# A change to a kernel

A Trainium2 kernel in raw Bass. Each change is traced through the code before it is run; then its result is given, and at the end why.

## The inputs

From the reference program:

~~~python
kernel_name = 'mk_macaron_d1_jaxref_r8_ac6f80'
~~~

The reference program's inputs, by name, type and shape:

~~~text
L0_attn_qkv: float32 [4, 1024, 128]
L0_attn_Wq: float32 [128, 128]
L0_attn_bq: float32 [128]
L0_attn_Wk: float32 [128, 32]
L0_attn_bk: float32 [32]
L0_attn_Wv: float32 [128, 32]
L0_attn_bv: float32 [32]
L0_attn_Wo: float32 [128, 128]
L0_attn_bo: float32 [128]
L0_attn_slopes: float32 [16]
L0_ffn_gate_w: float32 [8, 128]
L0_ffn_lb_bias: float32 [8]
L0_ffn_expert_gate_w: float32 [8, 64, 128]
L0_ffn_expert_up_w: float32 [8, 64, 128]
L0_ffn_expert_down_w: float32 [8, 128, 64]
L0_ffn_shared_gate_w: float32 [128, 128]
L0_ffn_shared_up_w: float32 [128, 128]
L0_ffn_shared_down_w: float32 [128, 128]
~~~

## The kernel

This version passes the check below. Parts that the changes do not touch are left out, as marked.

~~~python
from collections import namedtuple
from contextlib import ExitStack
import concourse.bass as bass
from concourse import mybir
F32 = mybir.dt.float32
BF16 = mybir.dt.bfloat16
ALU = mybir.AluOpType
ACT = mybir.ActivationFunctionType
AX = mybir.AxisListType
P = 128
BATCH, SEQ, DM = 4, 1024, 128
TILES = BATCH * SEQ // P
GT = 4
GN = GT * P
GROUPS = TILES // GT
HEADS, KVH, DH = 16, 4, 8
HPG = HEADS // KVH
UNITS = BATCH * KVH
EXPERTS, INTER = 8, 64
HT = (EXPERTS * INTER + 2 * INTER) // P
MT = EXPERTS * INTER // P
EPS = 1e-5
LOWEST = -3e38
QSCALE = float(DH) ** -0.5
BIAS_ROWS = 9
RUNS = [(0, 3), (1, 2), (2, 1)]
PARTS = sum(n for _, n in RUNS)
PRODS = DH * PARTS
K1 = BIAS_ROWS + PRODS
K2 = K1 + 2
RG = 64
SLOTS = 2
assert K2 <= RG and HPG == 2 * SLOTS
LOADS = 6
STORES = len(RUNS) + PARTS
HEAD_ORDER = (0, 2, 1, 3)
HALF = 512
QT = HALF // P
STEPS = [(j, kt) for j in range(2) for kt in range(QT * (j + 1))]
NSTEP = len(STEPS)
NEXP = NSTEP * SLOTS
def pass1_pieces():
    pairs = range(0, HPG, SLOTS)
    out = [(1, h, 2, 0, 2 * P, True) for h in pairs]
    out += [(t, h, 1, 0, P * (t + 1), True) for t in (2, 3) for h in HEAD_ORDER]
    out += [(0, h, 4, 0, P, True) for h in pairs]
    out += [(QT, h, 1, 0, HALF, False) for h in HEAD_ORDER]
    out += [(QT + 1, h, 2, HALF, 2 * P, True) for h in pairs]
    out += [(QT + 1, h, 1, 0, HALF, False) for h in HEAD_ORDER]
    for t in (2, 3):
        out += [(QT + t, h, 1, HALF, P * (t + 1), True) for h in HEAD_ORDER]
        out += [(QT + t, h, 1, 0, HALF, False) for h in HEAD_ORDER]
    return out
PIECES = pass1_pieces()
NP1 = len(PIECES)
FIRST_HALF = sum(t < QT for t, *_ in PIECES)
SECOND_STACK = PIECES.index((0, 0, 4, 0, P, True))
PER_STEP = [(2, 1, 0, 0), (0, 1, 1, 0), (0, 2, 2, 1), (0, 2, 0, 0), (0, 3, 0, 0), (0, 2, 0, 1),
            (0, 3, 1, 1), (1, 0, 2, 1), (0, 2, 0, 1), (0, 2, 0, 0), (1, 0, 2, 0), (2, 1, 0, 0)]
assert sum(map(sum, PER_STEP)) == NP1 and len(PER_STEP) == NSTEP
def part(s, k):
    start = sum(map(sum, PER_STEP[:s])) + sum(PER_STEP[s][:k])
    return range(start, start + PER_STEP[s][k])
RING, SBANK, OBANK = 3, 3, 7
LAG, PR_BUFS = 2, 5
BO_PARTS = 8
TILE_ORDER = [(c, i) for c in range(GROUPS) for i in (MT, *range(MT))]
FRONT = (0, 1, 2, 2, 2, 2, 2, 2)
FRONT_END = sum(FRONT)
SEL_AT, TOPS_AT = FRONT_END + 7, FRONT_END + 10
SLOPES_AT = 3
MASK_BUFS, MASK_PARTS = 3, MT
AHEAD = 6
def front_tiles(c):
    return range(sum(FRONT[:c]), sum(FRONT[:c + 1]))
EARLY = [(0, 0), (0, 0), (0, 0), (0, 2), (2, 1), (2, 1), (2, 1), (2, 1)]
assert len(EARLY) == GROUPS
def early(c, k):
    start = sum(map(sum, EARLY[:c])) + sum(EARLY[c][:k])
    return range(start, start + EARLY[c][k])
EARLY_END = sum(map(sum, EARLY))
TAIL = (3, 4)
LAST_SPLIT = EARLY_END + sum(TAIL) + 3
assert FIRST_HALF <= early(GROUPS - 1, 1).start and LAST_SPLIT < NP1
W1_STEP = 0
EV1_STEP = 3
EV0_STEP = QT + LAG
OT1_STEP = 4
OT0_STEP = 6
W0_STEP = 5
FFN_SEMS = ("ve", "rs", "xn", "T", "xA", "gl", "lg", "sig", "sel", "mT", "mk", "md", "hm", "G", "U", "sg", "h", "tot", "tops",
            "wds", "Y", "x", "ch_up", "ch_down", "ve2", "rs2", "xn2", "Tb", "xTb", "Q", "K", "V", "qf",
            "kf", "pq", "pk", "v", "dw0", "dw1", "out")
FfnSems = namedtuple("FfnSems", FFN_SEMS)
def after(eng, sem, value):
    if value > 0:
        eng.wait_ge(sem, value)
class Chain:
    def __init__(self, eng, sem):
        self.eng, self.sem = eng, sem
        self.base, self.n = 0, 0
    def at(self, base):
        self.base, self.n = base, 0
    def link(self, ins):
        self.n += 1
        ins.then_inc(self.sem, 1)
        self.eng.wait_ge(self.sem, self.base + self.n)
class Ring:
    def __init__(self):
        self.emptied = []
    def take(self, sem, value):
        n = len(self.emptied)
        self.emptied.append((sem, value))
        return n % RING, n
def over_groups(body):
    for c in range(GROUPS):
        body(c, c % 2, c == 0, c == GROUPS - 1)
def over_units(body):
    for i in range(UNITS):
        body(i, i % 2, i == 0, i == UNITS - 1)
def macaron(nc, dram, out):
    ctx = ExitStack()
    with ctx:
        def sb(name, shape, dt=F32):
            return ctx.enter_context(nc.sbuf_tensor(name, shape, dt))
        def sem(name):
            return ctx.enter_context(nc.semaphore(name))
        ps = ctx.enter_context(nc.psum_tensor("ps", [P, 8, 512], F32))
        q_scr = nc.dram_tensor("q_scr", [BATCH, HEADS * DH, PARTS, SEQ], BF16, kind="Internal").ap()
        k_scr = nc.dram_tensor("k_scr", [BATCH, KVH * DH, PARTS, SEQ], BF16, kind="Internal").ap()
        sel_scr = nc.dram_tensor("sel_scr", [EXPERTS, TILES * P], BF16, kind="Internal").ap()
        bias_scr = nc.dram_tensor("bias_scr", [HEADS, BIAS_ROWS, SEQ], BF16, kind="Internal").ap()
# ... lines 133 to 200 left out
        expert_mask = (mask_first, mask_second, mask_last)
        assert len(expert_mask) == MASK_BUFS
        pr = h_all[:, 0:PR_BUFS, 0:HPG, :]
        masked = h_all[:, 0:2, HPG, :].bitcast(BF16)
        SW = TILES * EXPERTS
# ... lines 206 to 227 left out
        s_dve = sem("s_dve")
        s_kz = sem("s_kz")
        s_ks0 = sem("s_ks0")
        s_mask = [sem("s_mask_first"), sem("s_mask_second"), sem("s_mask_last")]
        def ffn_sems(n):
            return FfnSems(*[sem(f"f{n}_{name}") for name in FFN_SEMS])
        f1, f2 = ffn_sems(1), ffn_sems(2)
        a_ld = [[sem("a_ld_first_even"), sem("a_ld_first_odd")], [sem("a_ld_second_even"), sem("a_ld_second_odd")]]
# ... lines 236 to 249 left out
        def xt(c):
            return x[:, bass.ds(c * GT, GT), :]
        def bank(b):
            return ps[:, b, :]
        def y_bank(qkv, par):
            return 7 - par if qkv else par
        @block.sync
        def _(sp):
            xd = dram["x"].rearrange("(c t p) f -> c p t f", t=GT, p=P)
            def load(names, s):
                for dst, name in names:
                    sp.dma_start(dst[tuple(slice(None) for _ in dst.shape)], dram[name]).then_inc(s, 16)
# ... lines 262 to 268 left out
            def store_choice(f):
                sp.wait_ge(f.mk, 1)
                rows = sel_scr.rearrange("e (a t p) -> a t e p", a=2, p=P)
                for a in range(2):
                    sp.dma_start(rows[a], selT[:, a, :]).then_inc(f.md, 16)
                sp.wait_ge(f.md, 16 * 2)
            def load_mask(f, c):
                after(sp, f.hm, MASK_PARTS * (c - MASK_BUFS + 1))
                rows = sel_scr.rearrange("(m k) n -> k m n", k=2)
                for k in range(2):
                    src = rows[k, None, :, c * GN:c * GN + GN].broadcast_to([INTER, MT, GN])
                    sp.dma_start(expert_mask[c % MASK_BUFS][k * INTER:k * INTER + INTER], src)\
                        .then_inc(s_mask[c % MASK_BUFS], 16)
            sp.wait_ge(s_bst, 1)
            sp.dma_start(bias_scr[:, 0:2, :], bias_st[:, 0, None, :].broadcast_to([HEADS, 2, SEQ])).then_inc(s_bdma, 16)
            sp.dma_start(bias_scr[:, 2:5, :], bias_st[:, 1:4, :]).then_inc(s_bdma, 16)
            for n in range(2):
                sp.dma_start(bias_scr[:, 5 + 2 * n:7 + 2 * n, :],
                             bias_st[:, 4 + n, None, :].broadcast_to([HEADS, 2, SEQ])).then_inc(s_bdma, 16)
            sp.wait_ge(s_bdma, 16 * 4)
            def store_parts(c, b, half):
                sp.wait_ge(f1.pq, c + 1)
                sp.wait_ge(f1.pk, c + 1)
                par = half
                n = slice(half * GN, half * GN + GN)
                dw = f1.dw1 if half else f1.dw0
                r = 0
                for part, products in RUNS:
                    sp.dma_start(q_scr[b, :, r:r + products, n],
                                 qp[:, par, part, None, :].broadcast_to([P, products, GN])).then_inc(dw, 16)
                    for m in range(products):
                        sp.dma_start(k_scr[b, :, r + m, n].rearrange("k (t n) -> t k n", t=GT), kp[:, par, m])\
                            .then_inc(dw, 16)
                    r += products
            def load_stack(i, par, g, half):
                s = a_ld[half][par]
                n = slice(half * HALF, half * HALF + HALF)
                for r in range(2):
                    at, h0 = RG * r, SLOTS * r
                    sp.dma_start(qs[at:at + BIAS_ROWS, par, half, :, :],
                                 bias_scr[HPG * g + h0:HPG * g + h0 + SLOTS, :, n].rearrange("h r n -> r h n"))\
                        .then_inc(s, 16)
                    sp.dma_start(ks[at + BIAS_ROWS:at + K1, par, n], k_units[i, :, n]).then_inc(s, 16)
                    sp.dma_start(qs[at + BIAS_ROWS:at + K1, par, half, :, :],
                                 q_units[i, h0:h0 + SLOTS, :, n].rearrange("h m n -> m h n")).then_inc(s, 16)
            def load_maxima(i, par, j):
                sp.wait_ge(a_wc, 2 * i + j + 1)
                for r in range(2):
                    w = HPG * QT
                    sp.dma_start(qs[RG * r + K1:RG * r + K2, par, j, :, :],
                                 wt[w * r:w * r + w, j, :])\
                        .then_inc(a_wd[j], 16)
            sp.wait_ge(s_kz, 1)
            sp.wait_ge(s_ks0, 4)
            store_choice(f1)
            for c in range(GROUPS):
                load_mask(f1, c)
            store_parts(0, 0, 0)
            sp.wait_ge(f1.dw0, 16 * STORES)
            load_stack(0, 0, 0, 0)
            store_parts(1, 0, 1)
            sp.wait_ge(f1.dw1, 16 * STORES)
            load_stack(0, 0, 0, 1)
            for half in range(2):
                load_stack(1, 1, 1, half)
            for c in range(2, GROUPS - 1):
                store_parts(c, c // 2, c % 2)
            load_maxima(0, 0, 0)
            store_parts(GROUPS - 1, BATCH - 1, 1)
            sp.wait_ge(f1.dw0, 16 * STORES * BATCH)
            sp.wait_ge(f1.dw1, 16 * STORES * BATCH)
            def reload(i, g):
                sp.wait_ge(a_ex, NEXP * (i - 2) + SLOTS * 2 * QT)
                load_stack(i, g % 2, g, 0)
                sp.wait_ge(a_ex, NEXP * (i - 1))
                load_stack(i, g % 2, g, 1)
            def unit_loads(i, par, first, last):
                load_maxima(i, par, 1)
                if not last:
                    load_maxima(i + 1, 1 - par, 0)
                if i + 2 < UNITS:
                    reload(i + 2, (i + 2) % KVH)
            over_units(unit_loads)
            store_choice(f2)
            for c in range(GROUPS - 2):
                load_mask(f2, c)
            od = out.rearrange("(c t p) f -> c p t f", t=GT, p=P)
            for c in range(GROUPS):
                if c < 2:
                    load_mask(f2, GROUPS - 2 + c)
                sp.wait_ge(f2.x, c + 1)
                sp.dma_start(od[c], xt(c)).then_inc(f2.out, 16)
            sp.wait_ge(f2.out, 16 * GROUPS)
        @block.gpsimd
        def _(pool):
            pool.memset(mhalf[:, :], -0.5)
            pool.memset(ones[:, :], 1.0)
# ... lines 366 to 369 left out
            def clear_keys():
                pool.wait_ge(s_init, 2)
                pool.memset(ks[:, :, :], 1.0).then_inc(s_kz, 1)
                pool.wait_ge(s_kz, 1)
            def rsqrt(c, par, ve_sem, xn_sem, rs_sem):
                pool.wait_ge(ve_sem, c + 1)
                after(pool, xn_sem, c - 1)
                pool.tensor_tensor(rstd[:, par, :], ve[:, par, :], mhalf[:, :], ALU.pow).then_inc(rs_sem, 1)
                pool.wait_ge(rs_sem, c + 1)
            def mask_hidden(f, n, c):
                b = c % MASK_BUFS
                uses = n * len(range(b, GROUPS, MASK_BUFS)) + c // MASK_BUFS + 1
                w = MT // MASK_PARTS
                for part in range(MASK_PARTS):
                    tiles = slice(w * part, w * part + w)
                    pool.wait_ge(f.h, HT * c + 1 + w * part + w)
                    if part == 0:
                        pool.wait_ge(s_mask[b], 32 * uses)
                    pool.tensor_tensor(h_all[:, c, tiles, :], h_all[:, c, tiles, :], expert_mask[b][:, tiles, :],
                                       ALU.mult).then_inc(f.hm, 1)
            over_groups(lambda c, par, first, last: rsqrt(c, par, f1.ve, f1.xn, f1.rs))
            clear_keys()
            pool.wait_ge(f1.xn, GROUPS)
            for c in range(AHEAD):
                mask_hidden(f1, 0, c)
            for c in range(GROUPS):
                rsqrt(c, c % 2, f1.ve2, f1.xn2, f1.rs2)
                if AHEAD + c < GROUPS:
                    mask_hidden(f1, 0, AHEAD + c)
            pool.wait_ge(s_late, 16 * len(late_loads))
            pool.wait_ge(f1.rs2, GROUPS)
            pool.wait_ge(f1.xn2, GROUPS)
            def add_bo(n):
                w = TILES // BO_PARTS
                t = slice(n * w, n * w + w)
                pool.tensor_tensor(x[:, t, :], x[:, t, :], bo[:, None, :].broadcast_to([P, w, P]), ALU.add)\
                    .then_inc(o_bo, 1)
            def load_v(i, par):
                after(pool, a_pv, NSTEP * (i - 1))
                pool.tensor_copy(vb[:, par, :, 0:DH], v_all[:, i, :, :]).then_inc(a_vb, 1)
            def values_and_bo(i, par, first, last):
                if not last:
                    load_v(i + 1, 1 - par)
                if i < BO_PARTS:
                    add_bo(i)
# ... lines 415 to 417 left out
            pool.wait_ge(o_bo, BO_PARTS)
            over_groups(lambda c, par, first, last: rsqrt(c, par, f2.ve, f2.xn, f2.rs))
            for c in range(GROUPS):
                mask_hidden(f2, 1, c)
        @block.scalar
        def _(act):
# ... lines 424 to 426 left out
            def constants():
                act.wait_ge(s_init, 2)
                act.wait_ge(s_const, 16 * len(const_loads))
                act.activation(cb[:, :, :], c128[:, 0:7 * P].rearrange("p (a n) -> p a n", n=P), copy).then_inc(s_cb, 1)
                act.activation(mask_w[:, HALF - P:HALF], c128[:, 7 * P:8 * P], copy).then_inc(s_cb, 1)
            def stack_constants():
                act.wait_ge(s_late, 16 * len(late_loads))
                act.activation(bqs[:, :], bq[:, :], copy, scale=QSCALE).then_inc(s_cb, 1)
                act.wait_ge(s_kz, 1)
                for r in range(2):
                    rows = slice(RG * r, RG * r + BIAS_ROWS)
                    for par in range(2):
                        act.activation(ks[rows, par, :], krows[rows, :], copy).then_inc(s_ks0, 1)
                act.wait_ge(s_cb, 3)
            def ffn_up(f, load_constants):
                def silu(k, b):
                    act.wait_ge(f.G, k + 1)
                    after(act, f.h, k - 1)
                    act.activation(sg[:, b, :], bank(3 + b), ACT.Silu).then_inc(f.sg, 1)
                def front(c, par, first, last):
                    act.wait_ge(f.T, c + 1)
                    act.activation(xnT_all[:, c, :], bank(7 * par), copy).then_inc(f.xA, 1)
                    for k in front_tiles(c):
                        silu(k, k % 2)
                    if load_constants and c == GROUPS - 2:
                        constants()
                over_groups(front)
                act.wait_ge(f.lg, GROUPS)
                act.activation(sc, lg, ACT.Sigmoid).then_inc(f.sig, 1)
                for k in range(FRONT_END, len(TILE_ORDER)):
                    if k == SEL_AT:
                        act.wait_ge(f.mT, 1)
# ... lines 459 to 461 left out
            def ffn_down(f, qkv):
                def xn_T(c, par):
                    act.wait_ge(f.Tb, c + 1)
                    after(act, f.K, c - 1)
                    act.activation(xnT[:, par, :], bank(3), copy).then_inc(f.xTb, 1)
                def qk(c, par):
                    act.wait_ge(f.Q, c + 1)
                    after(act, f.pq, c)
                    after(act, f.dw1 if par else f.dw0, 8 * STORES * (c - par))
                    act.activation(qp[:, par, 0, :], bank(5), ACT.Identity, bias=bqs[:, 0:1], scale=QSCALE)
                    act.activation(qf[:, :], bank(5), ACT.Identity, bias=bqs[:, 0:1], scale=QSCALE)\
                       .then_inc(f.qf, 1)
                    act.wait_ge(f.K, c + 1)
                    after(act, f.pk, c)
                    act.activation(kp[:, par, 0, :], ps[:, 4, P:2 * P], ACT.Identity, bias=bk[:, 0:1])
                    act.activation(kf[:, :], ps[:, 4, P:2 * P], ACT.Identity, bias=bk[:, 0:1]).then_inc(f.kf, 1)
                def body(c, par, first, last):
                    xn_T(c, par)
                    qk(c, par)
                if qkv:
                    over_groups(body)
            def out_evac(i, j):
                act.wait_ge(a_pv, NSTEP * i + (QT if j == 0 else NSTEP))
                after(act, a_on, 2 * i + j - 1)
                act.activation(osb[:, j, :], bank(OBANK), copy).then_inc(a_ov, 1)
            def attention():
                def body(i, par, first, last):
                    for s, (j, kt) in enumerate(STEPS):
                        lo = max(0, kt - QT * j) * P
                        after(act, a_pv, NSTEP * i + s - PR_BUFS + 1)
                        for p in range(SLOTS):
                            m = SLOTS * s + p
                            act.wait_ge(a_sc, NEXP * i + m + 1)
                            b = SBANK + 2 * p
                            act.activation(pr[:, (NSTEP * i + s) % PR_BUFS, p:HPG:SLOTS, lo:HALF], ps[:, b:b + 2, lo:HALF], ACT.Exp)\
                               .then_inc(a_ex, 1)
                            if p == 0 and s == EV1_STEP and not first:
                                out_evac(i - 1, 1)
                            if p == 0 and s == EV0_STEP:
                                out_evac(i, 0)
                over_units(body)
                out_evac(UNITS - 1, 1)
            def out_proj():
                def body(c, par, first, last):
                    act.wait_ge(o_T, c + 1)
                    after(act, o_y, c - 1)
                    act.activation(yT[:, par, :], bank(par), copy).then_inc(o_aT, 1)
                over_groups(body)
# ... lines 510 to 517 left out
        def _(dve):
            V = ALU
            def slope_parts():
                ch = Chain(dve, s_dve)
                dve.wait_ge(s_const, 16 * len(const_loads))
                for part in range(3):
                    ch.link(dve.tensor_copy(sparts[:, part:part + 1], slope[:, part:part + 1]))
                    ch.link(dve.tensor_copy(slope[:, 4 + part:5 + part], sparts[:, part:part + 1]))
                    if part < 2:
                        ch.link(dve.tensor_tensor(slope[:, part + 1:part + 2], slope[:, part:part + 1],
                                                  sparts[:, part:part + 1], V.subtract))
                ch.link(dve.tensor_scalar(slope[:, 3:4], slope[:, 0:1], -1.0, None, V.mult))
                return ch
# ... lines 531 to 550 left out
            def ln_stats(c, par, ch, s_ve):
                dve.memset(idle[:, 0:1], 0.0)
                for t in range(GT):
                    ins = dve.bn_stats(stats[:, par, t, :], x[:, c * GT + t, :])
                ch.link(ins)
                dve.memset(idle[:, 1:2], 0.0)
                for t in range(GT):
                    ins = dve.bn_aggr(mv[:, par, t, :], stats[:, par, t, :])
                ch.link(ins)
                dve.tensor_scalar(ve[:, par, :], mv[:, par, :, 1], EPS, None, V.add).then_inc(s_ve, 1)
            def ln_apply(c, par, s_rs, s_T, s_xn):
                after(dve, s_T, c)
                dve.wait_ge(s_rs, c + 1)
                for t in range(GT):
                    ins = dve.tensor_scalar(xn[:, t, :], x[:, c * GT + t, :], mv[:, par, t, 0:1],
                                            rstd[:, par, t:t + 1], V.subtract, V.mult)
                ins.then_inc(s_xn, 1)
            def ffn_up(f, first_ffn):
                ch = Chain(dve, f.ch_up)
                LN_LINKS, TOP_LINKS = 2, 17
                def hidden(k):
                    b = k % 2
                    dve.wait_ge(f.U, k + 1)
                    dve.wait_ge(f.sg, k + 1)
                    dve.tensor_tensor(h_all[:, TILE_ORDER[k][0], TILE_ORDER[k][1], :], bank(5 + b), sg[:, b, :], V.mult)\
                       .then_inc(f.h, 1)
                def statistics(c, par):
                    ch.at(LN_LINKS * c)
                    if first_ffn:
                        dve.wait_ge(s_x[c], 16)
                    ln_stats(c, par, ch, f.ve)
                def finish(c, par):
                    dve.wait_ge(f.gl, c + 1)
                    if first_ffn and c == 0:
                        dve.wait_ge(s_small, 16 * len(small_loads))
                    dve.tensor_tensor(lg[:, bass.ds(c * GT, GT), :],
                                      ps[:, 1 + par, 0:GT * EXPERTS].rearrange("p (t e) -> p t e", t=GT),
                                      lb[:, None, :].broadcast_to([P, GT, EXPERTS]), V.add).then_inc(f.lg, 1)
                def front(c, par, first, last):
                    if not last:
                        statistics(c + 1, 1 - par)
# ... lines 592 to 604 left out
                def wide(a):
                    return a[:, :, None].broadcast_to([P, TILES, EXPERTS])
                def choose():
                    later = iter(range(FRONT_END, len(TILE_ORDER)))
                    def tile_between():
                        hidden(next(later))
# ... lines 611 to 640 left out
                    ch.link(dve.tensor_tensor(routed[:, :, 0, :], wt, s2, V.add))
                    assert ch.n == TOP_LINKS, ch.n
                    dve.tensor_reduce(tot[:, :, :], routed[:, :, :, :].rearrange("p t w e -> p w e t"), AX.X, V.add)\
                       .then_inc(f.tot, 1)
                    return next(later)
                def scale_down():
                    dve.wait_ge(f.tops, 1)
                    dve.wait_ge(s_late, 16 * len(late_loads))
                    t2 = ps[:, 1, 0:2 * EXPERTS].rearrange("p (w e) -> p w e", w=2)
                    ch.link(dve.tensor_scalar(wmean[:, 1, :], t2[:, 1, :], 1.0, None, V.max))
# ... lines 651 to 666 left out
                finish(GROUPS - 1, 1)
                ch.at(LN_LINKS * GROUPS)
                start = choose()
                assert SEL_AT < start < TOPS_AT
                for k in range(start, len(TILE_ORDER)):
                    hidden(k)
                    if k == TOPS_AT:
                        scale_down()
            def ffn_down(f, qkv):
                ch = Chain(dve, f.ch_down)
                LN_LINKS, SPLIT_LINKS = 2, 2
                LINKS = LN_LINKS + SPLIT_LINKS
                def split(c, par):
                    dve.wait_ge(f.qf, c + 1)
                    dve.tensor_tensor(qres, qf[:, :], qp[:, par, 0, :], V.subtract)
                    dve.wait_ge(f.kf, c + 1)
                    ch.link(dve.tensor_tensor(kres, kf[:, :], kp[:, par, 0, :], V.subtract))
                    dve.tensor_copy(qp[:, par, 1, :], qres)
                    ch.link(dve.tensor_copy(kp[:, par, 1, :], kres))
                    dve.tensor_tensor(qp[:, par, 2, :], qres, qp[:, par, 1, :], V.subtract).then_inc(f.pq, 1)
                    dve.tensor_tensor(kp[:, par, 2, :], kres, kp[:, par, 1, :], V.subtract).then_inc(f.pk, 1)
                def values(c, b, half):
                    dve.wait_ge(f.V, c + 1)
                    dve.wait_ge(f.kf, c + 1)
                    vin = ps[:, 4, 0:GT * KVH * DH].rearrange("p (t g d) -> p g t d", t=GT, g=KVH)
                    bias = bv.rearrange("p (g d) -> p g d", g=KVH)[:, :, None, :].broadcast_to([P, KVH, GT, DH])
                    dve.tensor_tensor(v_all[:, KVH * b:KVH * b + KVH, GT * half:GT * half + GT, :], vin, bias, V.add)\
                       .then_inc(f.v, 1)
                def body(c, par, first, last):
                    dve.wait_ge(f.Y, c + 1)
                    y = bank(y_bank(qkv, par)).rearrange("p (t f) -> p t f", t=GT)
                    dve.tensor_tensor(xt(c), xt(c), y, V.add).then_inc(f.x, 1)
                    if qkv:
                        ch.at(0 if first else LINKS * c - SPLIT_LINKS)
                        dve.wait_ge(f.x, c + 1)
                        ln_stats(c, par, ch, f.ve2)
                        early_maxima(early(c, 0))
                        ln_apply(c, par, f.rs2, f.Tb, f.xn2)
                        if not first:
                            split(c - 1, 1 - par)
                            values(c - 1, (c - 1) // 2, 1 - par)
                        early_maxima(early(c, 1))
                def last_split():
                    ch.at(LINKS * GROUPS - SPLIT_LINKS)
                    split(GROUPS - 1, 1)
                over_groups(body)
                if qkv:
                    rows_out(0, 0, 0)
                    early_maxima(range(EARLY_END, EARLY_END + sum(TAIL)))
                    values(GROUPS - 1, BATCH - 1, 1)
                return last_split
            ring = Ring()
            def reduce(i, n):
                t, h, per, k0, w, diag = PIECES[n]
                done = NP1 * i + n + 1
                b, at = ring.take(a_out, done)
                dve.wait_ge(a_in, at + 1)
                if w == P:
                    m = mx[:, :, 0, 0, h:h + SLOTS]
                else:
                    m = mx[:, t // QT, 0 if diag else 1, t % QT, h:h + per]
                if diag and per == 1:
                    after(dve, a_out, done - HPG)
                    dve.memset(idle[:, 4 + h:5 + h], 0.0)
                    junk = masked[:, h // 2, h % 2 * HALF:h % 2 * HALF + w]
                    dve.tensor_tensor_reduce(out=junk, in0=ps[:, b, 0:w],
                                             in1=mask_w[:, HALF - w:HALF], scale=1.0, scalar=LOWEST,
                                             op0=V.add, op1=V.max, accum_out=m).then_inc(a_out, 1)
                else:
                    src = ps[:, b, 0:per * w].rearrange("p (h w) -> p h w", h=per)
                    if w == P:
                        src = ps[:, b, :].rearrange("p (j h w) -> p j h w", j=2, h=SLOTS)
                    dve.tensor_reduce(m, src, AX.X, V.max).then_inc(a_out, 1)
            links = Chain(dve, a_ch)
            def rows_out(i, par, j):
                b, at = ring.take(a_wc, 2 * i + j + 1)
                dve.wait_ge(a_in, at + 1)
                after(dve, a_wd[j], 32 * i)
                dve.tensor_copy(wt[:, j, :], ps[0:2 * HPG * QT, b, 0:P // 2].bitcast(BF16)).then_inc(a_wc, 1)
            def maxima(i, j):
                dve.wait_ge(a_out, NP1 * i + (NP1 if j else FIRST_HALF))
                m = mx[:, 0, 0]
                if j:
                    m = mm_[:, :, :]
                    links.link(dve.tensor_tensor(m, mx[:, 1, 0], mx[:, 1, 1], V.max))
                after(dve, a_wc, 2 * i + j)
                m = m.rearrange("p t (r s) -> p r s t", r=2)
                links.link(dve.tensor_scalar(wb[:, :, 0, :, :], m, -1.0, None, V.mult))
                dve.scalar_tensor_tensor(out=wb[:, :, 1, :, :], in0=m, scalar=-1.0, in1=wb[:, :, 0, :, :],
                                         op0=V.mult, op1=V.subtract).then_inc(a_w, 1)
            def early_maxima(some):
                for n in some:
                    reduce(0, n)
                    if n == FIRST_HALF - 1:
                        maxima(0, 0)
            def attention(last_split):
                def normalise(i, j):
                    b, at = ring.take(a_on, 2 * i + j + 1)
                    after(dve, a_on, 2 * i + j)
                    dve.wait_ge(a_in, at + 1)
                    o = bank(b).rearrange("p (m e) -> p m e", m=QT * HPG)
                    links.link(dve.reciprocal(rden[:, :], o[:, :, DH]))
                    dve.tensor_tensor(
                        attn[:, i, QT * j:QT * j + QT, :].rearrange("p t (h d) -> p (t h) d", h=HPG),
                        o[:, :, 0:DH], rden[:, :, None].broadcast_to([P, QT * HPG, DH]), V.mult)\
                       .then_inc(a_on, 1)
                for n in range(EARLY_END + sum(TAIL), NP1):
                    if n == LAST_SPLIT:
                        last_split()
                    reduce(0, n)
                maxima(0, 1)
                START_LINKS = 3
                UNIT_LINKS = 2 + 3
                def body(i, par, first, last):
                    links.at(START_LINKS + UNIT_LINKS * i - (0 if first else 1))
                    for s in range(NSTEP):
                        if not last:
                            for n in range(part(s, 0).start, part(s, 3).stop):
                                reduce(i + 1, n)
                                if n == FIRST_HALF - 1:
                                    maxima(i + 1, 0)
                        if s == W1_STEP:
                            rows_out(i, par, 1)
                        if s == OT1_STEP and not first:
                            normalise(i - 1, 1)
                        if s == OT0_STEP:
                            normalise(i, 0)
                        if s == W0_STEP and not last:
                            rows_out(i + 1, 1 - par, 0)
                    if not last:
                        maxima(i + 1, 1)
                over_units(body)
                normalise(UNITS - 1, 1)
            def out_proj():
                def gather(c, b, half, par):
                    after(dve, o_T, c - 1)
                    src = attn[:, bass.ds(KVH * b, KVH), GT * half:GT * half + GT, :]
                    dve.tensor_copy(sg[:, par, :].rearrange("p (t g e) -> p g t e", t=GT, g=KVH), src)\
                       .then_inc(o_an, 1)
                def residual(c, par):
                    dve.wait_ge(o_y, c + 1)
                    dve.tensor_tensor(xt(c), xt(c), bank(2 + par).rearrange("p (t f) -> p t f", t=GT), V.add)\
                       .then_inc(o_x, 1)
                dve.wait_ge(a_on, 2 * UNITS)
                dve.wait_ge(o_bo, BO_PARTS)
                gather(0, 0, 0, 0)
                gather(1, 0, 1, 1)
                gather(2, 1, 0, 0)
                residual(0, 0)
                gather(3, 1, 1, 1)
                residual(1, 1)
                for b in range(1, BATCH - 1):
                    gather(2 * b + 2, b + 1, 0, 0)
                    residual(2 * b, 0)
                    gather(2 * b + 3, b + 1, 1, 1)
                    residual(2 * b + 1, 1)
                residual(GROUPS - 2, 0)
                residual(GROUPS - 1, 1)
                dve.wait_ge(o_x, GROUPS)
            ffn_up(f1, True)
            last_split = ffn_down(f1, True)
            attention(last_split)
            out_proj()
            ffn_up(f2, False)
            ffn_down(f2, False)
        @block.tensor
        def _(pe):
            def mm(o, l, r, start=True, stop=True):
                return pe.matmul(o, l, r, start=start, stop=stop, skip_group_check=True)
            def turn(src, b):
                for t in range(GT):
                    ins = pe.transpose(ps[:, b, t * P:(t + 1) * P], src(t), ident)
                return ins
            def ffn_up(f):
                def up(k):
                    b = k % 2
                    c, tile = TILE_ORDER[k]
                    xT = xnT_all[:, c, :]
                    after(pe, f.sg, k - 1)
                    mm(bank(3 + b), wg[:, tile, :], xT).then_inc(f.G, 1)
                    after(pe, f.h, k - 1)
                    mm(bank(5 + b), wu[:, tile, :], xT).then_inc(f.U, 1)
                def logits(c, par):
                    pe.wait_ge(f.xA, c + 1)
                    after(pe, f.lg, c - 1)
                    for t in range(GT):
                        ins = mm(ps[:, 1 + par, EXPERTS * t:EXPERTS * t + EXPERTS], xnT_all[:, c, t * P:(t + 1) * P],
                                 gate_w[:, :])
                    ins.then_inc(f.gl, 1)
                def front(c, par, first, last):
                    pe.wait_ge(f.xn, c + 1)
                    after(pe, f.xA, c - 1)
                    turn(lambda t: xn[:, t, :], 7 * par).then_inc(f.T, 1)
                    if not first:
                        logits(c - 1, 1 - par)
                    if c == 1:
                        pe.wait_ge(s_w, 16 * len(ffn_loads))
                    for k in front_tiles(c):
                        up(k)
                def choice_T():
                    pe.wait_ge(s_cb, 2)
                    pe.wait_ge(f.sel, 1)
                    o = ps[:, 2, 0:P].bitcast(BF16)
                    for a in range(2):
                        half = sel[:, TILES // 2 * a:TILES // 2 * a + TILES // 2, :].rearrange("p t e -> p (t e)")
                        ins = pe.transpose(o[:, a * P:(a + 1) * P], half, ident_b)
                    ins.then_inc(f.mT, 1)
                def totals():
                    pe.wait_ge(f.tot, 1)
                    mm(ps[:, 1, 0:2 * EXPERTS], ones[:, :], tot[:, :, :].rearrange("p w e -> p (w e)"))\
                        .then_inc(f.tops, 1)
                over_groups(front)
                logits(GROUPS - 1, 1)
                for k in range(FRONT_END, len(TILE_ORDER)):
                    if k == SEL_AT:
                        choice_T()
# ... lines 883 to 885 left out
            def ffn_down(f, qkv):
                def early_pieces(some):
                    for n in some:
                        if n == 0:
                            pe.wait_ge(a_ld[0][0], 16 * LOADS)
                            pe.wait_ge(s_ks0, 4)
                        if n == SECOND_STACK:
                            pe.wait_ge(a_ld[1][0], 16 * LOADS)
                        piece(0, n)
                def down(c, par, transpose=False):
                    pe.wait_ge(f.hm, MASK_PARTS * (c + 1))
                    after(pe, f.x, c - 1)
                    if c == 1:
                        pe.wait_ge(f.h, len(TILE_ORDER))
                    for t in range(GT):
                        if transpose and t == GT // 2:
                            xn_T(c - 2)
                        if transpose and t == GT - 1:
                            early_pieces(early(c - 1, 0))
                        rows = slice(t * P, (t + 1) * P)
# ... lines 906 to 922 left out
                def xn_T(c):
                    pe.wait_ge(f.xn2, c + 1)
                    after(pe, f.xTb, c)
                    turn(lambda t: xn[:, t, :], 3).then_inc(f.Tb, 1)
                def body(c, par, first, last):
                    if not last:
                        down(c + 1, 1 - par, qkv and not first)
                    if qkv and last:
                        xn_T(c - 1)
                        early_pieces(early(c, 0))
                    if qkv and not first:
                        project(c - 1, 1 - par)
                        early_pieces(early(c, 1))
# ... lines 936 to 938 left out
                if qkv:
                    maxima_T(0, 0)
                    early_pieces(range(EARLY_END, EARLY_END + TAIL[0]))
                    xn_T(GROUPS - 1)
                    early_pieces(range(EARLY_END + TAIL[0], EARLY_END + sum(TAIL)))
                    project(GROUPS - 1, 1)
            ring = Ring()
            def slot(emptied_by, value):
                b, n = ring.take(emptied_by, value)
                if n >= RING:
                    pe.wait_ge(*ring.emptied[n - RING])
                return b
            def piece(i, n):
                t, h0, per, k0, w, diag = PIECES[n]
                par = i % 2
                at = RG * (h0 // SLOTS)
                b = slot(a_out, NP1 * i + n + 1)
                for k in range(per):
                    half, h = k // SLOTS, h0 % SLOTS + k % SLOTS
                    q0, key0 = (t + QT * half) * P, k0 + HALF * half
                    ins = mm(ps[:, b, k * w:k * w + w], qs[at:at + K1, par, q0 // HALF, h, q0 % HALF:q0 % HALF + P],
                             ks[at:at + K1, par, key0:key0 + w], start=k == 0, stop=per == 1)
                if per > 1:
                    o = ps[:, b, 0:per * w].rearrange("p (s n) -> p s n", s=per)
                    mask = mask_qk[at:at + RG, :, None, :].broadcast_to([RG, 2, per, P])
                    mm(o[:, :, w - P:w], spread[at:at + RG, 0, :], mask[:, 0], start=False)
                    ins = mm(o[:, :, w - RG:w], spread[at:at + RG, 1, :], mask[:, 1, :, RG:P], start=False)
                ins.then_inc(a_in, 1)
            def maxima_T(i, j):
                b = slot(a_wc, 2 * i + j + 1)
                pe.wait_ge(a_w, 2 * i + j + 1)
                pe.transpose(ps[0:2 * HPG * QT, b, 0:P // 2].bitcast(BF16), wb.rearrange("p r m s t -> p (r m s t)"),
                             ident_b).then_inc(a_in, 1)
            def out_T(i, j):
                b = slot(a_on, 2 * i + j + 1)
                pe.wait_ge(a_ov, 2 * i + j + 1)
                turn(lambda t: osb[:, j, t * P:(t + 1) * P], b).then_inc(a_in, 1)
            def score(i, s, p, par):
                j, kt = STEPS[s]
                lo = max(0, kt - QT * j) * P
                diag = kt >= QT * j
                after(pe, a_ex, NEXP * i + SLOTS * s + p - 1)
                for r in range(2):
                    at = RG * r
                    ins = mm(ps[:, SBANK + 2 * p + r, lo:HALF], ks[at:at + K2, par, kt * P:(kt + 1) * P],
                             qs[at:at + K2, par, j, p, lo:HALF], stop=not diag)
                if diag:
                    for half, w in enumerate((RG, P)):
                        for r in range(2):
                            rows = slice(RG * r, RG * r + RG)
                            ins = mm(ps[:, SBANK + 2 * p + r, lo:lo + w], spread[rows, half, :],
                                     mask_kq[rows, half, 0:w], start=False)
                ins.then_inc(a_sc, 1)
            def times_v(i, s, par):
                j, kt = STEPS[s]
                lo = max(0, kt - QT * j) * P
                last = kt == QT * (j + 1) - 1
                pe.wait_ge(a_ex, NEXP * i + SLOTS * (s + 1))
                if s == 0:
                    pe.wait_ge(a_vb, i + 1)
                if kt == 0:
                    after(pe, a_ov, 2 * i + j)
                for h in range(HPG):
                    ins = mm(ps[32 * h:32 * h + 32, OBANK, lo:HALF], vb[:, par, kt, :],
                             pr[:, (NSTEP * i + s) % PR_BUFS, h, lo:HALF],
                             start=(kt == 0), stop=last)
                ins.then_inc(a_pv, 1)
            def attention():
                def next_stack(i, par, half):
                    pe.wait_ge(a_ld[half][1 - par], 8 * LOADS * (i + 3 if par else i + 2))
                pe.wait_ge(a_ld[1][0], 16 * LOADS)
                for n in range(EARLY_END + sum(TAIL), NP1):
                    piece(0, n)
                pe.wait_ge(a_wd[0], 32)
                for p in range(SLOTS):
                    score(0, 0, p, 0)
                def body(i, par, first, last):
                    def pieces(s, k):
                        for n in () if last else part(s, k):
                            if n == 0:
                                next_stack(i, par, 0)
                            if n == SECOND_STACK:
                                next_stack(i, par, 1)
                            piece(i + 1, n)
                    for s in range(NSTEP):
                        pieces(s, 0)
                        if s + 1 == QT:
                            pe.wait_ge(a_wd[1], 32 * (i + 1))
                        if s + 1 == NSTEP and not last:
                            pe.wait_ge(a_wd[0], 32 * (i + 2))
                        for p in range(SLOTS):
                            if s + 1 < NSTEP:
                                score(i, s + 1, p, par)
                            elif not last:
                                score(i + 1, 0, p, 1 - par)
                            pieces(s, 1 + p)
                        if s >= LAG:
                            times_v(i, s - LAG, par)
                        elif not first:
                            times_v(i - 1, NSTEP + s - LAG, 1 - par)
                        pieces(s, 3)
                        if s == W1_STEP:
                            maxima_T(i, 1)
                        if s == OT1_STEP and not first:
                            out_T(i - 1, 1)
                        if s == OT0_STEP:
                            out_T(i, 0)
                        if s == W0_STEP and not last:
                            maxima_T(i + 1, 0)
                over_units(body)
                for s in range(NSTEP - LAG, NSTEP):
                    times_v(UNITS - 1, s, 1)
                out_T(UNITS - 1, 1)
            def out_proj():
                def attention_T(c, par):
                    pe.wait_ge(o_an, c + 1)
                    after(pe, o_aT, c - 1)
                    turn(lambda t: sg[:, par, t * P:(t + 1) * P], par).then_inc(o_T, 1)
                def body(c, par, first, last):
                    if not last:
                        attention_T(c + 1, 1 - par)
                    pe.wait_ge(o_aT, c + 1)
                    after(pe, o_x, c - 1)
                    for t in range(GT):
                        ins = mm(ps[:, 2 + par, t * P:(t + 1) * P], yT[:, par, t * P:(t + 1) * P], wo[:, :])
                    ins.then_inc(o_y, 1)
                attention_T(0, 0)
                over_groups(body)
            pe.wait_ge(s_small, 16 * len(small_loads))
            pe.wait_ge(s_init, 2)
            ffn_up(f1)
            pe.wait_ge(s_late, 16 * len(late_loads))
            ffn_down(f1, True)
            attention()
            out_proj()
            ffn_up(f2)
            ffn_down(f2, False)
def kernel(L0_attn_qkv, L0_attn_Wq, L0_attn_bq, L0_attn_Wk, L0_attn_bk, L0_attn_Wv, L0_attn_bv, L0_attn_Wo,
           L0_attn_bo, L0_attn_slopes, L0_ffn_gate_w, L0_ffn_lb_bias, L0_ffn_expert_gate_w, L0_ffn_expert_up_w,
           L0_ffn_expert_down_w, L0_ffn_shared_gate_w, L0_ffn_shared_up_w, L0_ffn_shared_down_w):
    import numpy as np
    import concourse.bacc as bacc
    from concourse.bass_utils import run_bass_kernel_spmd
    def arr(a):
        return np.ascontiguousarray(np.asarray(a))
    at = np.arange(P)
    ident = np.eye(P)
    future_k = np.where(at[None, :] > at[:, None], -1e30, 0.0)
    masks = np.zeros((P, 7 * P), np.float32)
    for n, (block, half) in enumerate([(m, half) for m in (ident, future_k.T, future_k) for half in range(2)]):
# ... lines 1089 to 1095 left out
    def up(experts, shared):
        w = np.concatenate([arr(experts).reshape(EXPERTS * INTER, DM), arr(shared)], 0)
        return arr(w.T.reshape(DM, HT, P))
    down = np.concatenate([arr(L0_ffn_expert_down_w).transpose(0, 2, 1).reshape(EXPERTS * INTER, DM),
                           arr(L0_ffn_shared_down_w).T], 0)
    data = {
# ... lines 1102 to 1108 left out
        "bk": arr(np.tile(arr(L0_attn_bk), GT)).reshape(P, 1),
# ... lines 1110 to 1118 left out
    dram = {n: nc.dram_tensor(f"in_{n}", a.shape, F32, kind="ExternalInput").ap() for n, a in data.items()}
    out = nc.dram_tensor("out", (BATCH * SEQ, DM), F32, kind="ExternalOutput").ap()
    macaron(nc, dram, out)
    r = run_bass_kernel_spmd(nc, [{f"in_{n}": a for n, a in data.items()}], core_ids=[0])
    return r.results[0]["out"].reshape(BATCH, SEQ, DM)
~~~

## The check

Each version is built for the chip and then run in the instruction-level simulator with its race detector on. The run must end, and the outputs must be finite and agree with the reference within bounds. A version can fail by a data race, a semaphore race, a deadlock, NaN or inf, wrong values, a read of memory that it has not written, or a refusal by the build. The simulator fills memory that was never written with NaN and refuses most reads of bytes that still belong to an earlier tile.

## Change 1, to the kernel above

~~~diff
--- before.py
+++ after.py
@@ -81,8 +81,13 @@
 EARLY_END = sum(map(sum, EARLY))
 TAIL = (3, 4)
 LAST_SPLIT = EARLY_END + sum(TAIL) + 3
+OWN = (5, 6, 6)
+assert EARLY_END + sum(TAIL) + sum(OWN) == NP1
+def own_pieces(k):
+    start = EARLY_END + sum(TAIL) + sum(OWN[:k])
+    return range(start, start + OWN[k])
 assert FIRST_HALF <= early(GROUPS - 1, 1).start and LAST_SPLIT < NP1
-W1_STEP = 0
+W1_STEP, W1_FIRST = 0, 1
 EV1_STEP = 3
 EV0_STEP = QT + LAG
 OT1_STEP = 4
@@ -318,11 +323,11 @@
                     sp.dma_start(qs[RG * r + K1:RG * r + K2, par, j, :, :],
                                  wt[w * r:w * r + w, j, :])\
                         .then_inc(a_wd[j], 16)
-            sp.wait_ge(s_kz, 1)
-            sp.wait_ge(s_ks0, 4)
             store_choice(f1)
             for c in range(GROUPS):
                 load_mask(f1, c)
+            sp.wait_ge(s_kz, 1)
+            sp.wait_ge(s_ks0, 4)
             store_parts(0, 0, 0)
             sp.wait_ge(f1.dw0, 16 * STORES)
             load_stack(0, 0, 0, 0)
@@ -770,22 +775,27 @@
                         attn[:, i, QT * j:QT * j + QT, :].rearrange("p t (h d) -> p (t h) d", h=HPG),
                         o[:, :, 0:DH], rden[:, :, None].broadcast_to([P, QT * HPG, DH]), V.mult)\
                        .then_inc(a_on, 1)
-                for n in range(EARLY_END + sum(TAIL), NP1):
-                    if n == LAST_SPLIT:
-                        last_split()
-                    reduce(0, n)
-                maxima(0, 1)
+                def own(k):
+                    for n in own_pieces(k):
+                        if n == LAST_SPLIT:
+                            last_split()
+                        reduce(0, n)
+                own(0)
                 START_LINKS = 3
                 UNIT_LINKS = 2 + 3
                 def body(i, par, first, last):
                     links.at(START_LINKS + UNIT_LINKS * i - (0 if first else 1))
                     for s in range(NSTEP):
+                        if first and s + 1 < len(OWN):
+                            own(s + 1)
+                            if s + 2 == len(OWN):
+                                maxima(0, 1)
                         if not last:
                             for n in range(part(s, 0).start, part(s, 3).stop):
                                 reduce(i + 1, n)
                                 if n == FIRST_HALF - 1:
                                     maxima(i + 1, 0)
-                        if s == W1_STEP:
+                        if s == (W1_FIRST if first else W1_STEP):
                             rows_out(i, par, 1)
                         if s == OT1_STEP and not first:
                             normalise(i - 1, 1)
@@ -1007,7 +1017,7 @@
                 def next_stack(i, par, half):
                     pe.wait_ge(a_ld[half][1 - par], 8 * LOADS * (i + 3 if par else i + 2))
                 pe.wait_ge(a_ld[1][0], 16 * LOADS)
-                for n in range(EARLY_END + sum(TAIL), NP1):
+                for n in own_pieces(0):
                     piece(0, n)
                 pe.wait_ge(a_wd[0], 32)
                 for p in range(SLOTS):
@@ -1021,6 +1031,9 @@
                                 next_stack(i, par, 1)
                             piece(i + 1, n)
                     for s in range(NSTEP):
+                        if first and s + 1 < len(OWN):
+                            for n in own_pieces(s + 1):
+                                piece(0, n)
                         pieces(s, 0)
                         if s + 1 == QT:
                             pe.wait_ge(a_wd[1], 32 * (i + 1))
@@ -1037,7 +1050,7 @@
                         elif not first:
                             times_v(i - 1, NSTEP + s - LAG, 1 - par)
                         pieces(s, 3)
-                        if s == W1_STEP:
+                        if s == (W1_FIRST if first else W1_STEP):
                             maxima_T(i, 1)
                         if s == OT1_STEP and not first:
                             out_T(i - 1, 1)
~~~

### Trace

1. The diff, hunk by hunk.
 - Constants: `OWN = (5, 6, 6)`, `own_pieces(k)`, an assert on the sum, and `W1_FIRST = 1`.
 - Sync queue: the waits on `s_kz` and `s_ks0` move from before `store_choice(f1)` to after the eight `load_mask` calls.
 - Vector `attention`: the loop over unit 0's remaining pieces becomes `own(0)` ahead of `body`. `own(1)` runs at s=0 and `own(2)` plus `maxima(0, 1)` at s=1 of unit 0. `rows_out(0, 0, 1)` moves to s=1. This touches the PSUM ring banks 0..2, `mx`, `wb`, `a_out`, `a_in`, `a_ch`, `a_w` and `a_wc`.
 - Tensor `attention`: `piece(0, n)` is split the same way, in two hunks.
 - Tensor: `maxima_T(0, 1)` moves to s=1.

2. Counts. `PIECES` has 2 + 8 + 2 = 12 first-half entries (`FIRST_HALF` = 12). Then come 4 + 2 + 4 + 16 = 26, so NP1 = 38. `EARLY` sums to 2 + 4*3 = 14, so `EARLY_END` = 14. `TAIL` adds 7, giving 21, and 21 + 17 = 38, so the assert holds. `own_pieces(0)` is 21..25, (1) is 26..31, (2) is 32..37. `LAST_SPLIT` = 24 falls in `own(0)`, so `last_split()` is still called once.

3. Moved Sync waits. Could `load_stack` now write `ks` before it is cleared? Both waits still stand ahead of `store_parts(0, 0, 0)` and the first `load_stack`, on the same queue. Could a mask buffer share bytes with `ks`? The allocation lines are left out. In the old order, however, all the first mask loads came after the constant `ks` rows were written (`s_ks0`), and those rows must survive into attention, so masks over those rows are ruled out. The Pool engine's `clear_keys` and the Scalar engine's `stack_constants` wait for nothing that Sync does between the two positions in the printed lines. No fault follows from this hunk.

4. Ring order. Do Tensor and Vector take the three banks in one sequence? Tensor, unit 0, s=0: pieces 26..31 of unit 0, then `pieces(0, 0)` = 0, 1 of unit 1, then `pieces(0, 1)` = 2 of unit 1. At s=1: pieces 32..37 of unit 0, then 3, 4 of unit 1, then `maxima_T(0, 1)`. Vector, s=0: `own(1)` = 26..31, then unit 1's 0, 1, 2. At s=1: `own(2)` = 32..37, `maxima(0, 1)`, then unit 1's 3, 4, then `rows_out(0, 0, 1)`. The sequences agree, so banks and `a_in` numbers agree.

5. The values carried for `a_out`. Both `reduce` and `piece` compute the value as `NP1 * i + n + 1`, which equals the running total of `a_out` only while all of unit i's reductions come before unit i+1's. Does that still hold? After `own(1)`, the reductions issued are unit 0's 0..31, so `a_out` can reach 32. Unit 1's piece 0 is then the 33rd increment, but its formula gives 38 + 0 + 1 = 39. Piece 1 is the 34th and carries 40; piece 2 is the 35th and carries 41. The numbers no longer match the count.

6. Who waits on those numbers first? Vector at s=0, unit 1:
 - n=0 is (1, 0, 2, 0, 256, True), per = 2, so it takes the `tensor_reduce` branch and waits only for `a_in`.
 - n=1 is (1, 2, 2, 0, 256, True), the same.
 - n=2 is (2, 0, 1, 0, 384, True), with `diag and per == 1`. It runs `after(dve, a_out, done - HPG)` with done = 41 and HPG = 4, so it waits for `a_out` >= 37.
 At that point 32 + 2 = 34 increments have been issued, all earlier on this same Vector queue. Only `reduce` increments `a_out` in the printed lines, and the remaining ones sit behind this wait. Can the queue pass it? The PSUM page of the Trainium skill states that the Vector queue is strict FIFO, so the wait cannot be met.

7. Does Tensor reach a state that would let Vector go on? No Tensor instruction increments `a_out`. Tensor is stopped as well: unit 0's piece 32 follows unit 1's 0, 1, 2 in the ring, and `slot` waits on `ring.emptied[n - RING]`, which is unit 1's piece 0 with (`a_out`, 39). The count is stuck at 34. Even had Vector passed n=2, it would have given 35, and Vector's next step would wait on `a_in` for piece 32. That is a second closed cycle.

8. Does control reach s=0 of unit 0 at all? `own(0)`: pieces 22..25 are diagonal with per = 1; for n=22 the wait is `a_out` >= 19, with 22 reductions issued ahead, which is met. `own(1)`: 26..29 are not diagonal; n=30 waits for 27 with 30 issued, and n=31 waits for 28 with 31 issued. Unit 1's stack: `next_stack(0, 0, 0)` asks `a_ld[0][1]` >= 8*6*2 = 96, and `load_stack(1, 1, 1, 0)` gives six loads of 16 = 96 early on Sync. Tensor passes `a_wd[0]` >= 32 because `load_maxima(0, 0, 0)` needs only `a_wc` >= 1 from `rows_out(0, 0, 0)`, which precedes attention. So the blocked wait is reached.

9. The `a_ch` chain, checked in its turn. `links.at(3 + 0 - 0)` runs at the start of `body(0)` with base 3, formerly after `maxima(0, 0)` (one link) and `maxima(0, 1)` (two). Now `maxima(0, 1)` runs after it: its first `link` sets n = 1 and waits for `a_ch` >= 4, while the count is 1 + 1 = 2. Is anything else incrementing `a_ch`? Printed uses are Vector links only, so this wait would also stand for ever. It lies later on the queue than step 6.

10. Other accesses of the new order. Unit 1's early reductions write `mx[:, 0]`, the first half; `maxima(0, 1)` reads `mx[:, 1]`, so its data is not overwritten by pieces 0..4. Scores of unit 0 at s=0, 1 use `j` = 0 and need only `a_wd[0]`; `a_wd[1]` is awaited at s+1 = 4, after `maxima_T(0, 1)` at s=1. These orderings would be sound.

11. Weighing. Three waits carry values tied to the old order: the self-wait at 37 with 34 reachable, the bank wait at 39, and the `a_ch` wait at 4 with 2 reachable. The first is met on every schedule, before any output is written. The forecast is a hang in unit 0's first step of attention, with Vector stopped at unit 1's piece 2.

Verdict before the run: it deadlocks (chance of passing: 2 in 100).

### Result

The version deadlocked.

~~~text
DeadlockException: Deadlock detected!
simulate(): machine quiescent with 61 timeline(s) still parked — deadlock:
  core 0 I-1102: parked on SemWait { wait: SyncWait { sync_type: semaphore, id: 213, ant_name: Some("a_sc"), wait_mode: sem_ge_imm, wait_value: Some(5), wait_reg: None }, receive_overhead_ns: 8 }
  core 0 I-228: parked on SemWait { wait: SyncWait { sync_type: semaphore, id: 210, ant_name: Some("a_wc"), wait_mode: sem_ge_imm, wait_value: Some(2), wait_reg: None }, receive_overhead_ns: 0 }
  core 0 I-3071: parked on SemWait { wait: SyncWait { sync_type: semaphore, id: 208, ant_name: Some("a_out"), wait_mode: sem_ge_imm, wait_value: Some(37), wait_reg: None }, receive_overhead_ns: 7 }
[cut]
~~~

## Trying a fix

Steps 5 to 7 found it: `a_out` parked at 37 is Vector's wait; `a_sc` 5 and `a_wc` 2 are followers. Counts must follow interleaved order. Step 9's `a_ch` base and the `maxima(0, 1)` wait (38, needing 41) need mending too. The message is cut.

~~~diff
--- before.py
+++ after.py
@@ -87,4 +87,12 @@
     start = EARLY_END + sum(TAIL) + sum(OWN[:k])
     return range(start, start + OWN[k])
+assert len(OWN) == 3
+def piece_count(i, n):
+    split, ahead = NP1 - OWN[-1], sum(PER_STEP[0])
+    if i == 0 and n >= split:
+        return ahead + n + 1
+    if i == 1 and n < ahead:
+        return split + n + 1
+    return NP1 * i + n + 1
 assert FIRST_HALF <= early(GROUPS - 1, 1).start and LAST_SPLIT < NP1
 W1_STEP, W1_FIRST = 0, 1
@@ -724,5 +732,5 @@
             def reduce(i, n):
                 t, h, per, k0, w, diag = PIECES[n]
-                done = NP1 * i + n + 1
+                done = piece_count(i, n)
                 b, at = ring.take(a_out, done)
                 dve.wait_ge(a_in, at + 1)
@@ -750,5 +758,5 @@
                 dve.tensor_copy(wt[:, j, :], ps[0:2 * HPG * QT, b, 0:P // 2].bitcast(BF16)).then_inc(a_wc, 1)
             def maxima(i, j):
-                dve.wait_ge(a_out, NP1 * i + (NP1 if j else FIRST_HALF))
+                dve.wait_ge(a_out, piece_count(i, (NP1 if j else FIRST_HALF) - 1))
                 m = mx[:, 0, 0]
                 if j:
@@ -785,5 +793,6 @@
                 UNIT_LINKS = 2 + 3
                 def body(i, par, first, last):
-                    links.at(START_LINKS + UNIT_LINKS * i - (0 if first else 1))
+                    if not first:
+                        links.at(START_LINKS + UNIT_LINKS * i - 1)
                     for s in range(NSTEP):
                         if first and s + 1 < len(OWN):
@@ -963,5 +972,5 @@
                 par = i % 2
                 at = RG * (h0 // SLOTS)
-                b = slot(a_out, NP1 * i + n + 1)
+                b = slot(a_out, piece_count(i, n))
                 for k in range(per):
                     half, h = k // SLOTS, h0 % SLOTS + k % SLOTS
~~~

Unit 1's pieces 0 to 2 count 33 to 35, unit 0's 32 to 37 count 36 to 41, and piece 3 counts 42. The blocked wait becomes 31, exactly the previous use of that junk slice; piece 32's bank waits for 33. The chain runs on from 1 to 3, and unit 1 starts at 7. The remaining risk is a race of the earlier scores or masks with buffers in left-out lines; a pass is likely. Chance of passing: 88 in 100.

The patched version passed the check.

The run confirms that `piece_count` and the continued `a_ch` chain together let the kernel end with right values in the simulator; the patched version was not run on a chip. No run tested the `maxima` and `links.at` hunks alone. The patch cures the fault, adds no wait and keeps both interleaved groups and the moved Sync waits. It gives up generality: `assert len(OWN) == 3` ties `piece_count` to a split into three groups.

## Why change 1 failed

A count worked out from unit and piece index is valid only in the issue order it assumes. The rule comes from the code, the queue order from the PSUM page. Before the change, issuing 21..37 ahead of `body` protected these lines. A chip would hang too, since the wait is unsatisfiable by count; not run.

The trace in hindsight. The forecast was right, and step 6 decided it. Step 10 goes too far with "These orderings would be sound": in the changed order unit 0's piece 34 would give the 38th increment, so the wait in `maxima(0, 1)` would not cover pieces 35..37, whose maxima it reads. Step 11's count of three waits leaves this one out. It leaves out further bank waits too: those of unit 0's pieces 33 and 34 carry 40 and 41, and that of piece 35 asks only for 33, though piece 32, the one before it in that bank, would give the 36th increment.

Step 9's second fault holds by the code. No run shows it, because step 6 blocks first; in the patched version the chain simply runs on in unit 0, since `links.at` is called only under `if not first:`.

Step 3 rested partly on left-out allocation lines. The patched version keeps the moved Sync waits and passes, which settles that doubt for the simulator only.

To carry over. When work of one loop unit is moved past the start of the next unit's, recount every semaphore value and chain base computed from unit and piece index against the new issue order. Matching producer and consumer order, as with the ring here, does not make those values right.
